# A change to a kernel

A Trainium2 kernel in Tile for eight cores. Each change is traced through the code before it is run; then its result is given, and at the end why.

## The inputs

From the reference program:

~~~python
kernel_name = 'mk_sandwich_d1_jaxref_r8_2a0493'
~~~

The reference program's inputs, by name, type and shape, before any split over the cores:

~~~text
L0_attn_x: bfloat16 [4, 512, 256]
L0_attn_Wq: bfloat16 [2048, 256]
L0_attn_Wkv: bfloat16 [256, 256]
L0_attn_Wkvh: bfloat16 [32, 256]
L0_attn_Wg: bfloat16 [32, 256]
L0_attn_Wout: bfloat16 [256, 2048]
L0_ffn_router: bfloat16 [256, 8]
L0_ffn_w_up_gate: bfloat16 [8, 256, 352]
L0_ffn_w_down: bfloat16 [8, 176, 256]
L0_ffn_shared_w_up_gate: bfloat16 [256, 1408]
L0_ffn_shared_w_down: bfloat16 [704, 256]
~~~

## The kernel

This version passes the check below.

~~~python
import numpy as np
import ml_dtypes
import concourse.bass as bass
import concourse.tile as tile
from concourse import mybir
BF = mybir.dt.bfloat16
F32 = mybir.dt.float32
AF = mybir.ActivationFunctionType
OP = mybir.AluOpType
AX = mybir.AxisListType
CAP = 640.0
ISQ = float(1.0 / np.sqrt(128.0))
def input_shard_spec():
    return {"L0_attn_x": (("core_a", "core_b"), None, None),
            "L0_attn_Wout": (None, ("core_a", "core_b", "hbm"))}
def _consts():
    inv = 10000.0 ** (-np.arange(0, 128, 2, dtype=np.float64) / 128)
    ang = np.arange(512)[None, :] * inv[:, None]
    cos = np.concatenate([np.cos(ang), np.cos(ang)], 0)
    sin = np.concatenate([-np.sin(ang), np.sin(ang)], 0)
    sel = np.zeros((128, 128))
    for e in range(8):
        sel[e, 16 * e:16 * e + 16] = 1.0
    tab = np.concatenate([cos, sin, sel], 1)
    coef = np.zeros((8, 128, 16))
    for p in range(8):
        for r in range(8):
            coef[p, :, r] = 1.0 if (r // 2) < (p // 2) else 0.0
            coef[p, :, 8 + r] = 1.0 if r == (p ^ 1) else 0.0
    f = lambda v: np.ascontiguousarray(v.astype(ml_dtypes.bfloat16))
    return f(tab), f(coef)
def kernel(tc: tile.TileContext, ins: dict, outs: list) -> None:
    nc = tc.nc
    tab, coef_np = _consts()
    tab_d = nc.inline_tensor(tab, name="rope_tab")
    coef_d = nc.inline_tensor(coef_np, name="coef_tab")
    x = ins["L0_attn_x"]
    out = outs[0]
    with tc.sbuf_pool(name="sb", bufs=1) as sb, tc.sbuf_pool(name="rot", bufs=3) as rot, \
            tc.psum_pool(name="ps", bufs=1) as ps, tc.manual_schedule():
        def T(shape, dt, name):
            return sb.tile(shape, dt, name=name)
        TAGBUFS = {"sa": 2, "sb": 1, "q": 1, "o": 3, "acc": 1}
        def bank(shape, dt, name, tag):
            return ps.tile(shape, dt, name=name, tag=tag, bufs=TAGBUFS[tag])
        def R(shape, dt, name):
            return rot.tile(shape, dt, name=name, tag=name)
        xk = T([128, 4, 256], BF, "xk")
        xr = x[0].rearrange("(j p) e -> p j e", p=128)
        nc.sync.dma_start(out=xk[:, 0:2, :], in_=xr[:, 0:2, :])
        nc.scalar.dma_start(out=xk[:, 2:4, :], in_=xr[:, 2:4, :])
        nc.scalar.preload_act_table_set("natural_log_exp_and_others")
        whg = T([64, 256], BF, "whg")
        wkv = T([128, 2, 256], BF, "wkv")
        nc.sync.dma_start(out=whg[0:32, :], in_=ins["L0_attn_Wg"][:, :])
        nc.scalar.dma_start(out=whg[32:64, :], in_=ins["L0_attn_Wkvh"][:, :])
        nc.sync.dma_start(out=wkv[:], in_=ins["L0_attn_Wkv"][:, :].rearrange("(b p) e -> p b e", p=128))
        cst = T([128, 1152], BF, "cst")
        wo = T([128, 2, 256], BF, "wo")
        wq = T([128, 16, 256], BF, "wq")
        for s in range(4):
            nc.sync.dma_start(out=wq[:, 4 * s:4 * s + 4, :],
                              in_=ins["L0_attn_Wq"][512 * s:512 * (s + 1), :].rearrange("(h p) e -> p h e", p=128))
            if s == 0:
                nc.sync.dma_start(out=cst[:], in_=tab_d[:, :])
                nc.sync.dma_start(out=wo[:], in_=ins["L0_attn_Wout"][:, :].rearrange("(b p) d -> p b d", p=128))
        cosk = cst[:, 0:512]
        sink = cst[:, 512:1024]
        sel = cst[0:8, 1024:1152]
        ones32 = T([128, 128], F32, "ones32")
        nc.vector.memset(ones32[:], 1.0)
        ones = T([128, 128], BF, "ones")
        nc.vector.memset(ones[:], 1.0)
        eps = T([128, 1], F32, "eps")
        nc.vector.memset(eps[:], 1e-5)
        ident = T([128, 128], BF, "ident")
        nc.gpsimd.affine_select(ident[:], ones[:], [[1, 128]], OP.is_equal, 0.0, base=0, channel_multiplier=-1)
        tri32 = T([128, 2, 128], F32, "tri32")
        nc.gpsimd.affine_select(tri32[:, 0, :], ones32[:], [[1, 128]], OP.is_gt, 0.0, base=0, channel_multiplier=-1)
        nc.gpsimd.affine_select(tri32[:, 1, :], ones32[:], [[1, 128]], OP.is_ge, 0.0, base=0, channel_multiplier=-1)
        cent = T([128, 2, 256], BF, "cent")
        nc.gpsimd.memset(cent[:], -1.0 / 256)
        for b in range(2):
            nc.gpsimd.tensor_scalar(cent[:, b, 128 * b:128 * (b + 1)], ident[:], 1.0, -1.0 / 256, OP.mult, OP.add)
        pid = nc.gpsimd.partition_id()
        c = pid % 2
        psel = T([128, 64], BF, "psel")
        nc.gpsimd.tensor_copy(psel[:].unsqueeze(2), ident[:].rearrange("p (i two) -> p i two", two=2)[:, :, bass.ds(c, 1)])
        mask = T([128, 64], BF, "mask")
        nc.gpsimd.tensor_copy(
            mask[:].unsqueeze(2), tri32[:, 1, :].rearrange("p (i two) -> p i two", two=2)[:, :, bass.ds(c, 1)])
        cq = T([128, 2, 256], BF, "cq")
        nc.gpsimd.tensor_copy(
            cq[:].unsqueeze(3), cst[:, 0:1024].rearrange("p (a i two) -> p a i two", a=2, two=2)[:, :, :, bass.ds(c, 1)])
        cosq, sinq = cq[:, 0, :], cq[:, 1, :]
        xq = T([128, 2, 256], BF, "xq")
        nc.gpsimd.dma_start(
            out=xq[:],
            in_=x[0].rearrange("(nb p two) e -> two p nb e", p=128, two=2)[bass.ds(c, 1)].rearrange("o p nb e -> p (o nb) e"))
        coef = T([128, 16], BF, "coef")
        nc.gpsimd.dma_start(out=coef[:], in_=coef_d[bass.ds(pid, 1), :, :].rearrange("o p f -> p (o f)"))
        vp = T([128, 4, 128], BF, "vp")
        vs = [T([128, 4, 130], BF, "vs%d" % h) for h in range(16)]
        for v in vs:
            nc.gpsimd.memset(v[:, :, 128:129], 1.0)
        wdum = T([128, 512], BF, "wdum")
        nc.vector.memset(wdum[:], 0.0)
        pt = []
        for i in range(4):
            p = T([128, 1280], BF, "pt%d" % i)
            nc.vector.memset(p[:, 256:320], 0.0)
            nc.vector.memset(p[:, 896:960], 0.0)
            pt.append(p)
        warm0 = bank([128, 512], F32, "warm", "acc")
        def dummy(n, tag=None):
            warm = warm0 if tag is None else bank([128, 512], F32, "warm", tag)
            for i in range(n):
                nc.tensor.matmul(warm[:], lhsT=wdum[:, 0:128], rhs=wdum[:], start=True, stop=True)
        wqT = [T([128, 2, 4, 128], BF, "wqT%d" % g) for g in range(4)]
        qrot = [T([128, 2, 256], BF, "qrot%d" % pr) for pr in range(8)]
        oTs = {}
        rl = T([128, 16, 2], F32, "rl")
        woT = T([128, 8, 512], BF, "woT")
        qstage = {}
        def wq_tr(g, tag):
            w_ps = bank([128, 2, 4, 128], BF, "wq_ps", tag)
            for hh in range(4):
                for k in range(2):
                    nc.tensor.transpose(w_ps[:, k, hh, :], wq[:, 4 * g + hh, 128 * k:128 * (k + 1)], ident[:])
            return w_ps
        def wq_ev(g, w_ps, eng):
            eng(wqT[g][:], w_ps[:])
        def q_proj(pr, tag="q"):
            q_ps = bank([128, 2, 256], F32, "q_ps", tag)
            for hh in range(2):
                for k in range(2):
                    nc.tensor.matmul(q_ps[:, hh, :], lhsT=wqT[pr // 2][:, k, 2 * (pr % 2) + hh, :], rhs=xqT[:, k, :],
                                     start=(k == 0), stop=(k == 1))
            q_sb = R([128, 2, 256], BF, "q_sb")
            nc.scalar.copy(q_sb[:], q_ps[:])
            q_sw = R([128, 2, 256], BF, "q_sw")
            nc.sync.dma_start(out=q_sw[0:64, :, :], in_=q_sb[64:128, :, :])
            nc.sync.dma_start(out=q_sw[64:128, :, :], in_=q_sb[0:64, :, :])
            qstage[pr] = (q_sb, q_sw)
        def q_rope(pr, add=nc.vector):
            bc = lambda t: t.unsqueeze(1).to_broadcast([128, 2, 256])
            q_sb, q_sw = qstage.pop(pr)
            qc = R([128, 2, 256], BF, "qc")
            nc.vector.tensor_tensor(qc[:], q_sb[:], bc(cosq), OP.mult)
            qs = R([128, 2, 256], BF, "qs")
            nc.vector.tensor_tensor(qs[:], q_sw[:], bc(sinq), OP.mult)
            add.tensor_tensor(qrot[pr][:], qc[:], qs[:], OP.add)
        def rstd(mv, n, name):
            rs = R([128, n], F32, "rs" + name)
            lnv = R([128, n], F32, "lnv" + name)
            nc.scalar.activation(lnv[:].unsqueeze(2), mv[:, :, 1:2], AF.Ln, bias=eps[:])
            nc.scalar.activation(rs[:], lnv[:], AF.Exp, scale=-0.5)
            return rs
        xl = T([128, 4, 256], BF, "xl")
        xkT = T([128, 2, 512], BF, "xkT")
        mvs, rss = [], []
        for half in range(2):
            st = R([128, 2, 6], F32, "stx")
            mv = R([128, 2, 2], F32, "mvx")
            for i in range(2):
                nc.vector.bn_stats(st[:, i, :], xk[:, 2 * half + i, :])
            for i in range(2):
                nc.vector.bn_aggr(mv[:, i, :], st[:, i, :])
            mvs.append(mv)
            rss.append(rstd(mv, 2, "x"))
        for j in range(4):
            nc.vector.tensor_scalar(xl[:, j, :], xk[:, j, :], mvs[j // 2][:, j % 2, 0:1], rss[j // 2][:, j % 2:j % 2 + 1],
                                    OP.subtract, OP.mult)
        dummy(7)
        wkvT_ps = bank([128, 2, 320], BF, "wkvT_ps", "sa")
        for k in range(2):
            nc.tensor.transpose(wkvT_ps[:, k, 256:320], whg[:, 128 * k:128 * (k + 1)], ident[0:64, 0:64])
            for b in range(2):
                nc.tensor.transpose(wkvT_ps[:, k, 128 * b:128 * (b + 1)], wkv[:, b, 128 * k:128 * (k + 1)], ident[:])
        wkvT = T([128, 2, 320], BF, "wkvT")
        nc.scalar.copy(wkvT[:], wkvT_ps[:])
        xT_ps = [bank([128, 2, 256], BF, "xT_ps%d" % i, "o" if i else "q") for i in range(2)]
        xq_ps = bank([128, 2, 256], F32, "xq_ps", "q")
        for j in range(4):
            for k in range(2):
                nc.tensor.transpose(xT_ps[j // 2][:, k, 128 * (j % 2):128 * (j % 2 + 1)], xl[:, j, 128 * k:128 * (k + 1)], ident[:])
            if j == 1:
                nc.scalar.copy(xkT[:, :, 0:256], xT_ps[0][:])
        nc.vector.tensor_copy(xkT[:, :, 256:512], xT_ps[1][:])
        for j in range(4):
            for k in range(2):
                nc.tensor.matmul(xq_ps[:, k, 64 * j:64 * j + 64], lhsT=xl[:, j, 128 * k:128 * (k + 1)], rhs=psel[:], start=True, stop=True)
        xqT = T([128, 2, 256], BF, "xqT")
        nc.scalar.copy(xqT[:], xq_ps[:])
        w0 = wq_tr(0, "sa")
        wq_ev(0, w0, nc.vector.tensor_copy)
        hd_ps = bank([128, 4, 64], F32, "hd_ps", "o")
        for j in range(4):
            for k in range(2):
                nc.tensor.matmul(hd_ps[:, j, :], lhsT=xkT[:, k, 128 * j:128 * (j + 1)], rhs=wkvT[:, k, 256:320],
                                 start=(k == 0), stop=(k == 1))
        ab = T([128, 4, 32], F32, "ab")
        nc.scalar.activation(ab[:], hd_ps[:, :, 0:32], AF.Abs)
        nc.scalar.activation(ab[:], ab[:], AF.Exp, scale=-1.0)
        nc.scalar.activation(ab[:], ab[:], AF.Ln, bias=ones32[:, 0:1])
        woTs = T([128, 512], BF, "woTs")
        woT_ps = bank([128, 2, 256], F32, "woT_ps", "o")
        for hh in range(2):
            for b in range(2):
                nc.tensor.matmul(woT_ps[:, hh, :], lhsT=wo[:, b, 128 * hh:128 * (hh + 1)], rhs=cent[:, b, :],
                                 start=(b == 0), stop=(b == 1))
        nc.vector.tensor_copy(woTs[:], woT_ps[:].rearrange("p a b -> p (a b)"))
        with tc.collective(replica_groups=[list(range(8))], shared_outs=[woT[:]], sems=1) as cc:
            (recv,) = cc.sems
            inc = cc.remote_dma_broadcast_einops(woT[:], woTs[:], remote_sem=recv, repeat="R p f -> S p R f")
            cc.wait_inc(recv, inc, acquire=[woT[:]])
        lf = T([128, 4, 32], F32, "lf")
        nc.vector.scalar_tensor_tensor(lf[:], hd_ps[:, :, 0:32], 0.0, ab[:], OP.min, OP.subtract)
        def prefix(dst, src, tri):
            nc.tensor.matmul(dst[:], lhsT=tri, rhs=src[:], start=True, stop=False, skip_group_check=True)
            for j in range(3):
                nc.tensor.matmul(dst[:, j + 1:4, :], lhsT=ones32[:], rhs=src[:, j:j + 1, :].to_broadcast([128, 3 - j, 32]),
                                 start=False, stop=(j == 2), skip_group_check=True)
        kp_ps = bank([128, 512], F32, "kp_ps", "sa")
        for k in range(2):
            nc.tensor.matmul(kp_ps[:], lhsT=wkvT[:, k, 0:128], rhs=xkT[:, k, :], start=(k == 0), stop=(k == 1))
        kc = T([128, 512], BF, "kc")
        ks = T([128, 512], BF, "ks")
        kr = T([128, 512], BF, "kr")
        nc.vector.tensor_tensor(kc[:], kp_ps[:], cosk, OP.mult)
        q0_ps = bank([128, 2, 256], F32, "q0_ps", "q")
        q0s_ps = bank([128, 2, 256], F32, "q0s_ps", "o")
        for hh in range(2):
            for k in range(2):
                nc.tensor.matmul(q0_ps[:, hh, :], lhsT=wqT[0][:, k, hh, :], rhs=xqT[:, k, :], start=(k == 0), stop=(k == 1))
        L_ps = bank([128, 4, 32], F32, "L_ps", "o")
        prefix(L_ps, lf, tri32[:, 0, :])
        ks_ps = bank([128, 512], F32, "ks_ps", "sa")
        for hf in range(2):
            for k in range(2):
                nc.tensor.matmul(ks_ps[64 * hf:64 * hf + 64, :], lhsT=wkvT[:, k, 64 - 64 * hf:128 - 64 * hf], rhs=xkT[:, k, :],
                                 start=(k == 0), stop=(k == 1))
        ce = T([128, 4, 32], F32, "ce")
        nc.scalar.activation(ce[:], L_ps[:], AF.Exp)
        q_proj(1, tag="acc")
        qc0 = R([128, 2, 256], BF, "qc")
        nc.vector.tensor_tensor(qc0[:], q0_ps[:], cosq.unsqueeze(1).to_broadcast([128, 2, 256]), OP.mult)
        av = T([128, 4, 32], F32, "av")
        nc.vector.tensor_tensor(av[:], ce[:], hd_ps[:, :, 32:64], OP.mult)
        kh_ps = bank([128, 4, 32], F32, "kh_ps", "o")
        for hh in range(2):
            for hf in range(2):
                for k in range(2):
                    nc.tensor.matmul(q0s_ps[64 * hf:64 * hf + 64, hh, :], lhsT=wqT[0][:, k, hh, 64 - 64 * hf:128 - 64 * hf],
                                     rhs=xqT[:, k, :], start=(k == 0), stop=(k == 1))
        prefix(kh_ps, av, tri32[:, 1, :])
        nc.vector.tensor_tensor(ks[:], ks_ps[:], sink, OP.mult)
        nc.vector.tensor_tensor(kr[:], kc[:], ks[:], OP.add)
        qs0 = R([128, 2, 256], BF, "qs")
        nc.vector.tensor_tensor(qs0[:], q0s_ps[:], sinq.unsqueeze(1).to_broadcast([128, 2, 256]), OP.mult)
        nc.gpsimd.tensor_tensor(qrot[0][:, 1, :], qc0[:, 1, :], qs0[:, 1, :], OP.add)
        nc.vector.tensor_tensor(qrot[0][:, 0, :], qc0[:, 0, :], qs0[:, 0, :], OP.add)
        khk = T([128, 4, 16], F32, "khk")
        nc.scalar.mul(khk[:], kh_ps[:, :, 0:16], ISQ)
        khv = T([128, 4, 16], F32, "khv")
        nc.vector.tensor_copy(khv[:], kh_ps[:, :, 16:32])
        def v_scale(h):
            for g in range(2):
                nc.gpsimd.tensor_tensor(vs[h][:, 2 * g:2 * g + 2, 0:128], vp[:, 2 * g:2 * g + 2, :],
                                        khv[:, 2 * g:2 * g + 2, h:h + 1].to_broadcast([128, 2, 128]), OP.mult)
        def scores(h):
            p = pt[h % 4]
            sa = bank([128, 448], F32, "sa", "sa")
            s2 = s2all[:, 256 * (h % 2):256 * (h % 2) + 192]
            dst = [sa[:, 0:256], sa[:, 256:448], s2[:, 0:128], s2[:, 128:192]]
            for j in range(4):
                nc.tensor.matmul(dst[j], lhsT=kr[:, 128 * j:128 * (j + 1)], rhs=qrot[h // 2][:, h % 2, 64 * j:256], start=True, stop=True)
            for j in range(4):
                nc.scalar.activation(p[:, 256 * j + 64 * j:256 * (j + 1)], dst[j], AF.Exp, scale=khk[:, j, h:h + 1])
        def mask_diag(h):
            diag = pt[h % 4][:].rearrange("p (j s) -> p j s", s=320)[:, :, 0:64]
            nc.vector.tensor_tensor(diag, diag, mask[:].unsqueeze(1).to_broadcast([128, 4, 64]), OP.mult)
        s2all = bank([128, 512], F32, "s2all", "sb")
        obank, osbs = {}, {}
        def pv(h, tag="o"):
            p = pt[h % 4]
            ob = bank([128, 512], F32, "o_ps", tag)
            o_ps = ob[:, 0:260].rearrange("p (a b) -> p a b", a=2)
            obank[h] = (o_ps, ob[:, 384:512].bitcast(BF).rearrange("p (a b) -> p a b", a=2))
            for nb in range(2):
                jm = 2 * nb + 2
                for j in range(jm):
                    nc.tensor.matmul(o_ps[:, nb, 0:129], lhsT=p[:, 256 * j + 128 * nb:256 * j + 128 * (nb + 1)],
                                     rhs=vs[h][:, j, 0:129], start=(j == 0), stop=(j == jm - 1))
        def pv_recip(h):
            nc.vector.reciprocal(rl[:, h, :].unsqueeze(2), obank[h][0][:, :, 128:129])
        def pv_norm(h):
            o_sb = R([128, 2, 128], BF, "o_sb")
            nc.vector.tensor_tensor(o_sb[:], obank[h][0][:, :, 0:128], rl[:, h, :].unsqueeze(2).to_broadcast([128, 2, 128]), OP.mult)
            osbs[h] = o_sb
        def o_tr(h):
            ot_ps = obank[h][1]
            o_sb = osbs.pop(h)
            for nb in range(2):
                nc.tensor.transpose(ot_ps[:, nb, :], o_sb[:, nb, :], ident[:])
            oT = R([128, 256], BF, "oT")
            nc.vector.tensor_copy(oT[:].rearrange("p (a b) -> p a b", a=2), ot_ps)
            oTs[h] = oT
        def w_out(h):
            oT = oTs.pop(h)
            for nb in range(2):
                nc.tensor.matmul(acc[:, nb, :], lhsT=oT[:, 128 * nb:128 * (nb + 1)],
                                 rhs=woT[:, h // 2, 256 * (h % 2):256 * (h % 2) + 256],
                                 start=(h == 0 and nb == 0), stop=(h == 15), skip_group_check=True)
        wrt = T([128, 2, 8], BF, "wrt")
        wsg = T([128, 2, 1472], BF, "wsg")
        nc.vector.memset(wsg[:, :, 1408:1472], 0.0)
        wgu = T([128, 2, 2, 8, 176], BF, "wgu")
        wgs = wgu[:].rearrange("p a k e (r c) -> p a k c (e r)", c=11)
        wsd = T([128, 6, 256], BF, "wsd")
        nc.vector.memset(wsd[64:128, 5, :], 0.0)
        wdn = T([128, 11, 256], BF, "wdn")
        wsg_r = ins["L0_ffn_shared_w_up_gate"][:, :].rearrange("(k p) m -> p k m", p=128)
        loads = [(wrt[:], ins["L0_ffn_router"][:, :].rearrange("(k p) e -> p k e", p=128)),
                 (wsg[:, 0, 0:1408], wsg_r[:, 0, :]), (wsg[:, 1, 0:1408], wsg_r[:, 1, :])]
        for k in range(2):
            for a in range(2):
                loads.append((wgu[:, a, k, :, :],
                              ins["L0_ffn_w_up_gate"][:, 128 * k:128 * (k + 1), 176 * a:176 * (a + 1)].rearrange("e p m -> p e m")))
        loads.append((wsd[:, 0:5, :], ins["L0_ffn_shared_w_down"][0:640, :].rearrange("(j p) d -> p j d", p=128)))
        loads.append((wsd[0:64, 5, :], ins["L0_ffn_shared_w_down"][640:704, :]))
        loads.append((wdn[:], ins["L0_ffn_w_down"][:, :, :].rearrange("e (r c) d -> (e r) c d", c=11)))
        trip = T([128, 128], BF, "trip")
        tri = T([128, 128], BF, "tri")
        ident32 = T([128, 128], F32, "ident32")
        xmv = T([128, 2, 2], F32, "xmv")
        xs, vx = xmv[:, :, 0:1], xmv[:, :, 1:2]
        xqc = T([128, 2, 256], F32, "xqc")
        for it in range(16):
            inr = lambda h: 0 <= h < 16
            scores(it)
            if it == 0:
                vp_ps = bank([128, 4, 128], F32, "vp_ps", "acc")
                for j in range(4):
                    for k in range(2):
                        nc.tensor.matmul(vp_ps[:, j, :], lhsT=xkT[:, k, 128 * j:128 * (j + 1)], rhs=wkvT[:, k, 128:256],
                                         start=(k == 0), stop=(k == 1))
                nc.vector.tensor_copy(vp[:], vp_ps[:])
                v_scale(0)
            for h in range(1, 4) if it == 0 else range(it + 3, min(it + 4, 16)):
                v_scale(h)
            if it == 0:
                acc = bank([128, 2, 256], F32, "acc_o", "acc")
            if it in (0, 1, 2):
                wtr = wq_tr(it + 1, "o" if it else "q")
                wq_ev(it + 1, wtr, nc.vector.tensor_copy)
            prs = {1: (2, 3), 2: (4,), 3: (5,), 5: (6,), 7: (7,)}.get(it, ())
            rp = {0: 1, 2: 2, 4: 3, 5: 4, 7: 5, 9: 6, 11: 7}.get(it)
            rope = rp is not None
            if rope and rp == 1:
                q_rope(rp)
            if inr(it - 1):
                mask_diag(it - 1)
            if inr(it - 2):
                pv(it - 2)
                pv_recip(it - 2)
            if inr(it - 3):
                o_tr(it - 3)
            if inr(it - 2):
                pv_norm(it - 2)
            if rope and rp > 1:
                q_rope(rp, nc.gpsimd if rp in (4,) else nc.vector)
            for pr in prs:
                q_proj(pr, "o" if pr == 3 else "q")
            if it in (12, 13):
                xst = R([128, 6], F32, "xst")
                nc.vector.bn_stats(xst[:], xq[:, it - 12, :])
                nc.vector.bn_aggr(xmv[:, it - 12, :], xst[:])
            if inr(it - 4):
                w_out(it - 4)
            if loads:
                d_, s_ = loads.pop(0)
                nc.sync.dma_start(out=d_, in_=s_)
        nc.gpsimd.tensor_copy(ident32[:], ident[:])
        nc.gpsimd.tensor_copy(trip[:].unsqueeze(1), tri32[:, bass.ds(c, 1), :])
        nc.gpsimd.tensor_copy(tri[:], tri32[:, 0, :])
        nc.gpsimd.tensor_tensor(xqc[:], xq[:], xs.to_broadcast([128, 2, 256]), OP.subtract)
        pv(14, "q")
        mask_diag(15)
        pv_recip(14)
        o_tr(13)
        pv_norm(14)
        w_out(12)
        pv(15, "sa")
        w_out(13)
        rlf = rl[:].rearrange("p a b -> p (a b)")
        okb = T([128, 2, 32], BF, "okb")
        fl_ps = bank([128, 32], F32, "fl_ps", "sa")
        pv_recip(15)
        nc.vector.tensor_scalar(okb[:, 0, :], rlf, 1e30, None, OP.is_lt)
        nc.vector.tensor_scalar(okb[:, 1, :], rlf, 1e-30, None, OP.is_gt)
        pv_norm(15)
        o_tr(14)
        for nb in range(2):
            nc.tensor.matmul(fl_ps[0:1, :], lhsT=ones[:, 0:1], rhs=okb[:, nb, :], start=(nb == 0), stop=(nb == 1))
        fl32 = T([1, 32], F32, "fl32")
        fl = T([1, 1], F32, "fl")
        nc.scalar.activation(fl32[:], fl_ps[0:1, :], AF.Copy, accum_out=fl[:])
        o_tr(15)
        w_out(14)
        w_out(15)
        flag = nc.values_load(fl[0:1, 0:1].bitcast(mybir.dt.int32))
        with tc.If(flag != 0x46000000):
            bias = T([128, 4, 256], F32, "bias")
            nc.vector.memset(bias[:], -1e30)
            for j in range(4):
                nc.vector.tensor_scalar(bias[:, j, 64 * j:64 * j + 64], mask[:], 1e30, -1e30, OP.mult, OP.add)
                if j < 3:
                    nc.vector.memset(bias[:, j, 64 * j + 64:256], 0.0)
            nc.tensor.matmul(acc[:].rearrange("p a b -> p (a b)"), lhsT=wdum[:, 0:128], rhs=wdum[:], start=True, stop=False,
                             skip_group_check=True)
            qh = T([128, 256], BF, "qh")
            vh = T([128, 4, 130], BF, "vh")
            kh = T([128, 4], F32, "kh")
            wh = T([128, 256], BF, "wh")
            t = T([128, 4, 256], F32, "t")
            tm = T([128, 2, 256], F32, "tm")
            mm = T([128, 2], F32, "mm")
            dm = T([128, 2, 128], F32, "dm")
            pe = T([128, 4, 256], BF, "pe")
            rr = T([128, 2], F32, "rr")
            oo = T([128, 2, 128], BF, "oo")
            ot = T([128, 2, 128], BF, "ot")
            nc.gpsimd.memset(vh[:, :, 128:129], 1.0)
            qall = T([128, 16, 256], BF, "qall")
            for pr in range(8):
                nc.gpsimd.tensor_copy(qall[:, 2 * pr:2 * pr + 2, :], qrot[pr][:])
            with tc.For_i(0, 16) as h:
                nc.gpsimd.tensor_copy(qh[:].unsqueeze(1), qall[:, bass.ds(h, 1), :])
                nc.gpsimd.tensor_tensor(vh[:, :, 0:128], vp[:], khv[:, :, bass.ds(h, 1)].to_broadcast([128, 4, 128]), OP.mult)
                nc.gpsimd.tensor_copy(kh[:].unsqueeze(2), khk[:, :, bass.ds(h, 1)])
                nc.gpsimd.tensor_copy(wh[:].unsqueeze(1),
                                      woT[:].rearrange("p r (two e) -> p (r two) e", two=2)[:, bass.ds(h, 1), :])
                for jj in range(2):
                    s_ps = bank([128, 2, 256], F32, "s_ps", "sa")
                    for j in range(2):
                        nc.tensor.matmul(s_ps[:, j, :], lhsT=kr[:, 256 * jj + 128 * j:256 * jj + 128 * j + 128], rhs=qh[:], start=True, stop=True)
                        nc.vector.scalar_tensor_tensor(t[:, 2 * jj + j, :], s_ps[:, j, :], kh[:, 2 * jj + j:2 * jj + j + 1],
                                                       bias[:, 2 * jj + j, :], OP.mult, OP.add)
                nc.vector.tensor_tensor(tm[:], t[:, 0:2, :], t[:, 2:4, :], OP.max)
                nc.vector.tensor_tensor(tm[:, 0, :], tm[:, 0, :], tm[:, 1, :], OP.max)
                mt_ps = bank([128, 2, 128], F32, "mt_ps", "q")
                for nb in range(2):
                    nc.tensor.transpose(mt_ps[:, nb, :], tm[:, 0, 128 * nb:128 * nb + 128], ident32[:])
                nc.vector.tensor_reduce(mm[:].unsqueeze(2), mt_ps[:], AX.X, OP.max)
                nc.vector.tensor_tensor(dm[:], ident32[:].unsqueeze(1).to_broadcast([128, 2, 128]),
                                        mm[:].unsqueeze(2).to_broadcast([128, 2, 128]), OP.mult)
                mb_ps = bank([128, 256], F32, "mb_ps", "q")
                nc.tensor.matmul(mb_ps[:], lhsT=ones32[:], rhs=dm[:].rearrange("p a b -> p (a b)"), start=True, stop=True)
                nc.vector.tensor_tensor(t[:], t[:], mb_ps[:].unsqueeze(1).to_broadcast([128, 4, 256]), OP.subtract)
                nc.scalar.activation(pe[:], t[:], AF.Exp)
                of_ps = bank([128, 2, 130], F32, "of_ps", "o")
                for nb in range(2):
                    for j in range(4):
                        nc.tensor.matmul(of_ps[:, nb, 0:129], lhsT=pe[:, j, 128 * nb:128 * nb + 128], rhs=vh[:, j, 0:129],
                                         start=(j == 0), stop=(j == 3))
                nc.vector.reciprocal(rr[:].unsqueeze(2), of_ps[:, :, 128:129])
                nc.vector.tensor_tensor(oo[:], of_ps[:, :, 0:128], rr[:].unsqueeze(2).to_broadcast([128, 2, 128]), OP.mult)
                ott_ps = bank([128, 2, 128], BF, "ott_ps", "q")
                for nb in range(2):
                    nc.tensor.transpose(ott_ps[:, nb, :], oo[:, nb, :], ident[:])
                nc.vector.tensor_copy(ot[:], ott_ps[:])
                for nb in range(2):
                    nc.tensor.matmul(acc[:, nb, :], lhsT=ot[:, nb, :], rhs=wh[:], start=False, stop=False, skip_group_check=True)
        y = T([128, 2, 256], F32, "y")
        def stats(src, name):
            st = R([128, 6], F32, "st" + name)
            mv = R([128, 1, 2], F32, "mv" + name)
            nc.vector.bn_stats(st[:], src)
            nc.vector.bn_aggr(mv[:, 0, :], st[:])
            return mv, rstd(mv, 1, name)
        yc = [T([128, 256], F32, "yc%d" % nb) for nb in range(2)]
        x2T_ps = [bank([128, 2, 128], F32, "x2T_ps%d" % nb, "sa") for nb in range(2)]
        x2T = [T([128, 2, 128], BF, "x2T%d" % nb) for nb in range(2)]
        x2Tl = [T([128, 2, 128], BF, "x2Tl%d" % nb) for nb in range(2)]
        dummy(10, "q")
        sta, mva, ra, cov, u, vy, ry = [[None] * 2 for _ in range(7)]
        def a_stats(nb):
            sta[nb] = R([128, 6], F32, "sta")
            nc.vector.bn_stats(sta[nb][:], acc[:, nb, :])
        def a_aggr(nb):
            mva[nb] = R([128, 1, 2], F32, "mva")
            nc.vector.bn_aggr(mva[nb][:, 0, :], sta[nb][:])
            ra[nb] = rstd(mva[nb], 1, "a")
        def a_cov(nb):
            cov[nb] = R([128, 1], F32, "cov")
            junk = R([128, 256], BF, "junk")
            nc.vector.scalar_tensor_tensor(junk[:], acc[:, nb, :], 2.0 / 256, xqc[:, nb, :], OP.mult, OP.mult, accum_out=cov[nb][:])
        def y_u(nb):
            u[nb] = R([128, 1], F32, "u")
            nc.vector.scalar_tensor_tensor(u[nb][:], mva[nb][:, 0, 1:2], ra[nb][:], cov[nb][:], OP.mult, OP.add)
        def y_var(nb):
            vy[nb] = R([128, 1, 2], F32, "vy")
            nc.vector.scalar_tensor_tensor(vy[nb][:, 0, 1:2], u[nb][:], ra[nb][:], vx[:, nb, :], OP.mult, OP.add)
            ry[nb] = rstd(vy[nb], 1, "y")
        def y_c(nb):
            nc.vector.scalar_tensor_tensor(yc[nb][:], acc[:, nb, :], ra[nb][:], xqc[:, nb, :], OP.mult, OP.add)
        def x2_mm(nb):
            dg = R([128, 128], F32, "dg")
            nc.vector.tensor_scalar(dg[:], ident32[:], ry[nb][:], None, OP.mult)
            for k in range(2):
                nc.tensor.matmul(x2T_ps[nb][:, k, :], lhsT=yc[nb][:, 128 * k:128 * (k + 1)], rhs=dg[:], start=True, stop=True)
        def x2_ev(nb):
            nc.vector.tensor_copy(x2T[nb][:], x2T_ps[nb][:])
        a_stats(0)
        a_aggr(0)
        a_cov(0)
        a_stats(1)
        y_u(0)
        a_aggr(1)
        y_var(0)
        a_cov(1)
        y_c(0)
        y_u(1)
        x2_mm(0)
        dummy(1, "q")
        y_var(1)
        y_c(1)
        nc.scalar.preload_act_table_set("silu_and_others")
        for nb in range(2):
            nc.gpsimd.tensor_tensor(y[:, nb, :], yc[nb][:], xs[:, nb, :].to_broadcast([128, 256]), OP.add)
        hs = [[T([128, 2, 128], BF, "hs%d_%d" % (i, nb)) for i in range(3)] for nb in range(2)]
        hr = [[T([128, 2, 128], BF, "hr%d_%d" % (i, nb)) for i in range(6)] for nb in range(2)]
        wbc = T([128, 256], BF, "wbc")
        gtags = ["o", "q", "o", "sa", "o", "sa"]
        gn = [0]
        def gate_up(nb, chunks, lhs):
            gu = bank([128, 2, 2, 128], F32, "gu", gtags[gn[0] % 6])
            gn[0] += 1
            for i, ch in enumerate(chunks):
                for a in range(2):
                    for k in range(2):
                        nc.tensor.matmul(gu[:, i, a, :], lhsT=lhs(a, k, ch), rhs=x2T[nb][:, k, :], start=(k == 0), stop=(k == 1))
            n = len(chunks)
            sg = R([128, 2, 128], BF, "sg")
            nc.scalar.activation(sg[:, 0:n, :], gu[:, 0:n, 0, :], AF.Silu)
            return gu[:, 0:n, 1, :], sg[:, 0:n, :]
        def lhs_s(a, k, ch):
            return wsg[:, k, 704 * a + 128 * ch:704 * a + 128 * ch + 128]
        def lhs_r(a, k, ch):
            return wgs[:, a, k, ch, :]
        def shared(nb, p):
            up, sg = gate_up(nb, (2 * p, 2 * p + 1), lhs_s)
            nc.vector.tensor_tensor(hs[nb][p][:], sg, up, OP.mult)
        def wbc_b(nb, n):
            return wbc[:, 128 * nb:128 * (nb + 1)].unsqueeze(1).to_broadcast([128, n, 128])
        def routed(nb, p, scaled, eng=nc.vector):
            n = 2 if p < 5 else 1
            up, sg = gate_up(nb, range(2 * p, 2 * p + n), lhs_r)
            if scaled:
                eng.tensor_tensor(sg, sg, wbc_b(nb, n), OP.mult)
            nc.vector.tensor_tensor(hr[nb][p][:, 0:n, :], sg, up, OP.mult)
        def scale(nb, p, eng):
            n = 2 if p < 5 else 1
            eng.tensor_tensor(hr[nb][p][:, 0:n, :], hr[nb][p][:, 0:n, :], wbc_b(nb, n), OP.mult)
        def down_s(nb):
            for jc in range(6):
                nc.tensor.matmul(accf[nb][:], lhsT=hs[nb][jc // 2][:, jc % 2, :], rhs=wsd[:, jc, :], start=(jc == 0), stop=False)
        def down_r(nb, order):
            for p in order:
                for ch in range(2 * p, min(2 * p + 2, 11)):
                    nc.tensor.matmul(accf[nb][:], lhsT=hr[nb][p][:, ch % 2, :], rhs=wdn[:, ch, :], start=False,
                                     stop=(p == order[-1] and ch in (2 * p + 1, 10)))
        x2_mm(1)
        for nb in range(2):
            x2_ev(nb)
            nc.vector.tensor_tensor(x2Tl[nb][:], x2T_ps[nb][:], x2T[nb][:], OP.subtract)
        shared(0, 0)
        shared(0, 1)
        lg_ps = bank([128, 2, 8], F32, "lg_ps", "o")
        for nb in range(2):
            for i, t in enumerate((x2T[nb], x2Tl[nb])):
                for k in range(2):
                    nc.tensor.matmul(lg_ps[:, nb, :], lhsT=t[:, k, :], rhs=wrt[:, k, :], start=(i + k == 0), stop=(i + k == 2))
        lg = T([128, 2, 8], F32, "lg")
        nc.vector.tensor_copy(lg[:], lg_ps[:])
        top = T([128, 2, 8], F32, "top")
        for nb in range(2):
            nc.vector.max(top[:, nb, :], lg[:, nb, :])
        selm = T([128, 2, 8], BF, "selm")
        nc.vector.tensor_tensor(selm[:], lg[:], top[:, :, 1:2].to_broadcast([128, 2, 8]), OP.is_ge)
        every = T([128, 8, 16], BF, "every")
        with tc.collective(replica_groups=[list(range(8))], shared_outs=[every[:]], sems=1) as cc:
            (recv,) = cc.sems
            inc = cc.remote_dma_broadcast_einops(every[:], selm[:].rearrange("p a b -> p (a b)"), remote_sem=recv, repeat="R p f -> S p R f")
            cc.wait_inc(recv, inc, acquire=[every[:]])
        selp = T([128, 2, 8], BF, "selp")
        wev = T([128, 8, 16], BF, "wev")
        wsum = T([128, 16], BF, "wsum")
        def capacity():
            nc.gpsimd.tensor_copy(selp[:].rearrange("p a b -> p (a b)").unsqueeze(1).unsqueeze(1),
                                  every[:].rearrange("p (b two) f -> p b two f", two=2)[:, bass.ds(pid // 2, 1), bass.ds(1 - c, 1), :])
            nc.vector.tensor_tensor(wev[:], every[:], coef[:, 0:8].unsqueeze(2).to_broadcast([128, 8, 16]), OP.mult)
            with nc.allow_low_precision("counts up to 8"):
                nc.vector.tensor_reduce(wsum[:], wev[:].rearrange("p r f -> p f r"), AX.X, OP.add)
        def positions():
            pos_ps = bank([128, 2, 8], F32, "pos_ps", "o")
            flat = pos_ps[:].rearrange("p a b -> p (a b)")
            kw = dict(stop=False, skip_group_check=True)
            nc.tensor.matmul(pos_ps[:], lhsT=tri[:], rhs=selm[:], start=True, **kw)
            nc.tensor.matmul(pos_ps[:, 1, :], lhsT=ones[:], rhs=selm[:, 0, :], start=False, **kw)
            for a in range(2):
                nc.tensor.matmul(pos_ps[:], lhsT=ones[:], rhs=wsum[:, 8 * a:8 * a + 8].unsqueeze(1).to_broadcast([128, 2, 8]),
                                 start=False, **kw)
            nc.tensor.matmul(pos_ps[:, 1, :], lhsT=ones[:], rhs=selp[:, 0, :], start=False, **kw)
            nc.tensor.matmul(pos_ps[:], lhsT=trip[:], rhs=selp[:], start=False, stop=True, skip_group_check=True)
            cwk = T([128, 2, 8, 16], BF, "cwk")
            rep16 = lambda t: t.unsqueeze(3).to_broadcast([128, 2, 8, 16])
            nc.vector.scalar_tensor_tensor(cwk[:], rep16(pos_ps[:]), CAP, rep16(cw[:]), OP.is_lt, OP.mult)
            return cwk
        def combine(cwk):
            wbc_ps = bank([128, 256], F32, "wbc_ps", "o")
            for nb in range(2):
                nc.tensor.matmul(wbc_ps[:, 128 * nb:128 * (nb + 1)], lhsT=cwk[:, nb, :, :].rearrange("p e r -> p (e r)"),
                                 rhs=ident[:], start=True, stop=True)
            nc.vector.tensor_copy(wbc[:], wbc_ps[:])
        shared(0, 2)
        routed(0, 0, False)
        routed(0, 1, False)
        th = T([128, 2, 1], F32, "th")
        nc.gpsimd.tensor_tensor(th[:], top[:, :, 0:1], top[:, :, 1:2], OP.subtract)
        nc.scalar.activation(th[:], th[:], AF.Tanh, scale=0.5)
        w2 = T([128, 2, 1], F32, "w2")
        nc.gpsimd.tensor_scalar(w2[:], th[:], -0.5, 0.5, OP.mult, OP.add)
        first = T([128, 2, 8], F32, "first")
        nc.vector.tensor_tensor(first[:], lg[:], top[:, :, 0:1].to_broadcast([128, 2, 8]), OP.is_ge)
        cw = T([128, 2, 8], F32, "cw")
        nc.gpsimd.tensor_tensor(cw[:], selm[:], w2[:].to_broadcast([128, 2, 8]), OP.mult)
        nc.gpsimd.tensor_tensor(first[:], first[:], th[:].to_broadcast([128, 2, 8]), OP.mult)
        nc.gpsimd.tensor_tensor(cw[:], cw[:], first[:], OP.add)
        for p in range(2, 4):
            routed(0, p, False)
        accf = [bank([128, 256], F32, "accf%d" % nb, "sb" if nb else "acc") for nb in range(2)]
        capacity()
        routed(0, 4, False)
        routed(0, 5, False)
        shared(1, 0)
        s11 = gate_up(1, (2, 3), lhs_s)
        cwk = positions()
        nc.vector.tensor_tensor(hs[1][1][:], s11[1], s11[0], OP.mult)
        s12 = gate_up(1, (4, 5), lhs_s)
        combine(cwk)
        r10 = gate_up(1, (0, 1), lhs_r)
        down_s(0)
        for p in (2, 3):
            scale(0, p, nc.vector)
        nc.vector.tensor_tensor(hs[1][2][:], s12[1], s12[0], OP.mult)
        for p in (4, 5):
            scale(0, p, nc.vector)
        nc.vector.tensor_tensor(hr[1][0][:], r10[1], r10[0], OP.mult)
        for p in (0, 1):
            scale(0, p, nc.gpsimd)
        scale(1, 0, nc.gpsimd)
        down_r(0, (2, 3, 4, 5, 0, 1))
        half = T([128, 1], F32, "half")
        nc.gpsimd.memset(half[:], -0.5)
        z = T([128, 2, 256], F32, "z")
        zo = T([128, 2, 256], BF, "zo")
        out_r = out.rearrange("b (nb p two) e -> nb p b two e", p=128, two=2)
        allz = [T([128, 8, 256], BF, "allz%d" % nb) for nb in range(2)]
        def norm(nb):
            st = R([128, 6], F32, "stf")
            mv = R([128, 1, 2], F32, "mvf")
            nc.vector.bn_stats(st[:], accf[nb][:])
            nc.vector.bn_aggr(mv[:, 0, :], st[:])
            if nb:
                rs = rstd(mv, 1, "f")
            else:
                rs = R([128, 1], F32, "rsp")
                nc.gpsimd.tensor_tensor(rs[:], mv[:, 0, 1:2], eps[:], OP.add)
                nc.gpsimd.tensor_tensor(rs[:], rs[:], half[:], OP.pow)
            nc.vector.tensor_scalar(z[:, nb, :], accf[nb][:], mv[:, 0, 0:1], None, OP.subtract)
            return rs
        def send(nb, rs):
            nc.vector.scalar_tensor_tensor(zo[:, nb, :], z[:, nb, :], rs[:], y[:, nb, :], OP.mult, OP.add)
            with tc.collective(replica_groups=[list(range(8))], shared_outs=[allz[nb][:]], sems=1) as cc:
                inc = cc.remote_dma_broadcast_einops(allz[nb][:], zo[:, nb, :], remote_sem=cc.sems[0], repeat="R p f -> S p R f")
                cc.wait_inc(cc.sems[0], inc, acquire=[allz[nb][:]])
            for hf in range(2):
                eng = nc.sync if hf == 0 or nb == 0 else nc.scalar
                eng.dma_start(out=out_r[nb][:, 2 * hf:2 * hf + 2, :, :],
                              in_=allz[nb][:, 4 * hf:4 * hf + 4, :].rearrange("p (b two) e -> p b two e", two=2))
        rs0 = norm(0)
        routed(1, 1, True)
        send(0, rs0)
        routed(1, 2, True)
        routed(1, 3, True)
        routed(1, 4, True, nc.gpsimd)
        routed(1, 5, True)
        nc.scalar.preload_act_table_set("natural_log_exp_and_others")
        down_s(1)
        down_r(1, (0, 1, 2, 3, 4, 5))
        send(1, norm(1))
~~~

## The check

Each version is built for the chip and then run in the instruction-level simulator with its race detector on. The run must end, and the outputs must be finite and agree with the reference within bounds. A version can fail by a data race, a semaphore race, a deadlock, NaN or inf, wrong values, a read of memory that it has not written, or a refusal by the build. The simulator fills memory that was never written with NaN and refuses most reads of bytes that still belong to an earlier tile. Tile gives a tile its slot at its first write; tiles of one tag take their slots in the order in which the code first writes them, while other ready work may be reordered; a deadlock over slots is found when the kernel is built. The race detector takes semaphore waits and drains, with what follows from them, as order. Queue order serves between TensorE's matmuls and transposes, except in the row-tile case below; on another engine it does not order a compute instruction's write after an earlier compute instruction's read, whatever the distance. It also counts as data races, when nothing orders them, two engines on one PSUM bank and 32-partition quadrant, reads included; two matmuls from different row tiles of one tiling mode into one bank and quadrant; and two Pool instructions in which different Q7 cores both read or both write the same 16 partitions, the cores being counted from each operand's start partition. A wait on an engine's compute instruction covers its earlier compute instructions. Most reads of SBUF or PSUM bytes last written under another tensor's name are refused, padding included.

## Change 1, to the kernel above

~~~diff
--- before.py
+++ after.py
@@ -3,6 +3,7 @@
 import concourse.bass as bass
 import concourse.tile as tile
 from concourse import mybir
+from concourse.libnrt import PhysicalAddress, get_dma_mask_from_physical, logical_to_physical_core_id
 BF = mybir.dt.bfloat16
 F32 = mybir.dt.float32
 AF = mybir.ActivationFunctionType
@@ -683,21 +684,29 @@
             return rs
         def send(nb, rs):
             nc.vector.scalar_tensor_tensor(zo[:, nb, :], z[:, nb, :], rs[:], y[:, nb, :], OP.mult, OP.add)
-            with tc.collective(replica_groups=[list(range(8))], shared_outs=[allz[nb][:]], sems=1) as cc:
-                inc = cc.remote_dma_broadcast_einops(allz[nb][:], zo[:, nb, :], remote_sem=cc.sems[0], repeat="R p f -> S p R f")
-                cc.wait_inc(cc.sems[0], inc, acquire=[allz[nb][:]])
+            for arm in tc.SwitchCoreId([mybir.EngineType.Pool]):
+                base = arm.logical - arm.logical % 8
+                core = [PhysicalAddress.from_phys(logical_to_physical_core_id(base + r, arm.node_id_4), node_id=arm.node_id_4)
+                        for r in range(8)]
+                masks = [get_dma_mask_from_physical(pa.phys, core[0].phys) for pa in core]
+                r = arm.logical % 8
+                cc.remote_dma(allz[nb][:, r, :], zo[:, nb, :], remote_sem=cc.sems[nb], pid=core[0].pnc, routing_id=core[0].rid,
+                              dma_engine_mask=masks[r])
+                if r == 0:
+                    cc.wait_inc(cc.sems[nb], sum(bin(m).count("1") for m in masks), acquire=[allz[nb][:]])
             for hf in range(2):
                 eng = nc.sync if hf == 0 or nb == 0 else nc.scalar
                 eng.dma_start(out=out_r[nb][:, 2 * hf:2 * hf + 2, :, :],
                               in_=allz[nb][:, 4 * hf:4 * hf + 4, :].rearrange("p (b two) e -> p b two e", two=2))
-        rs0 = norm(0)
-        routed(1, 1, True)
-        send(0, rs0)
-        routed(1, 2, True)
-        routed(1, 3, True)
-        routed(1, 4, True, nc.gpsimd)
-        routed(1, 5, True)
-        nc.scalar.preload_act_table_set("natural_log_exp_and_others")
-        down_s(1)
-        down_r(1, (0, 1, 2, 3, 4, 5))
-        send(1, norm(1))
+        with tc.collective(replica_groups=[list(range(8))], shared_outs=[allz[0][:], allz[1][:]], sems=2) as cc:
+            rs0 = norm(0)
+            routed(1, 1, True)
+            send(0, rs0)
+            routed(1, 2, True)
+            routed(1, 3, True)
+            routed(1, 4, True, nc.gpsimd)
+            routed(1, 5, True)
+            nc.scalar.preload_act_table_set("natural_log_exp_and_others")
+            down_s(1)
+            down_r(1, (0, 1, 2, 3, 4, 5))
+            send(1, norm(1))
~~~

### Trace

1. The diff, in its order.
 - Import hunk: adds `PhysicalAddress`, `get_dma_mask_from_physical` and `logical_to_physical_core_id`. No buffer is touched.
 - `send`, transfer: the eight-way broadcast from `zo[:, nb, :]` into `allz[nb]` becomes a `cc.remote_dma` inside `tc.SwitchCoreId([mybir.EngineType.Pool])`. It uses slice `allz[nb][:, r, :]`, semaphore `cc.sems[nb]`, target `core[0]` and `masks[r]`.
 - `send`, wait: `cc.wait_inc` stands under `if r == 0:`, with the popcount sum of eight masks.
 - `send`, output: the two `dma_start` lines are context and stay unconditional.
 - Tail: one collective with `shared_outs=[allz[0][:], allz[1][:]]` and `sems=2` encloses `norm(0)` to `send(1, norm(1))`.
 - No pool tag, PSUM bank or tile size changes.

2. Does `cc` resolve inside `send`? `send` is defined before the last `with ... as cc`, but it is called only inside that block. `cc` is a local of `kernel`, closed over by `send`, so the call sees the newest binding. `r` is bound in `send` itself, and its comprehension has its own `r`. The `r` of other functions is untouched. This closes by Python scoping.

3. Shapes. `zo` is `[128, 2, 256]` BF, so `zo[:, nb, :]` is [128, 256]. `allz[nb]` is `[128, 8, 256]`, so `allz[nb][:, r, :]` is [128, 256]. Both are SBUF and BF, 512 bytes per partition, with the partition in dim 0. Arm 0 writes slice 0, arm 3 writes slice 3 and arm 7 writes slice 7. The eight slices are disjoint. No DMA names PSUM and no cast occurs, so the operands agree.

4. Semaphores on the target. For `nb = 0` all eight arms name `cc.sems[0]`; for `nb = 1` they name `cc.sems[1]`. Can the second send satisfy the first wait? The old code opened a collective with `sems=1` per send; the new one takes two semaphores, so the streams stay apart.
   The threshold is `sum(bin(m).count("1") for m in masks)`, all eight senders together. If each enabled engine gives one increment, only complete arrival reaches it. The Trainium skill's DMA page says each participating engine's final ordered write counts its own data, and that only the full count means landed. The mask helpers' bodies are left out, so the popcount of one mask is not known. The threshold sums the same masks that the transfers receive.

5. Can a sender start before the target is ready? `shared_outs` now names both tiles in one block. The collective's entry handshake is not printed. Each `allz[nb]` has a unique name in pool `sb` with `bufs=1`, and its only earlier appearance is the `T(...)` call. No old reader of it exists on the target, so an early write meets no stale access in the printed lines.

6. Source hazards. `zo[:, 0, :]` is written by VectorE through `scalar_tensor_tensor`, then read by the remote DMA. `zo[:, 1, :]` is another slice, and no later line rewrites either. Tile orders the write before the DMA, and no write after a pending read arises here.

7. Work moved into the collective. `routed(1, 1..5)`, `down_s(1)` and `down_r(1, ...)` now stand inside the block, in their former order. `accf[1]` keeps tag `sb`, and `gate_up` keeps its tag sequence from `gtags`. The second send needs `norm(1)`, which needs no remote data from the first, so no circular wait over `allz` appears.

8. Who writes `allz` on each core? Trial core, logical 0: `base = 0`, `r = 0`, and the destination is `pid=core[0].pnc, routing_id=core[0].rid`, which is itself. Logical 3: `base = 0`, `r = 3`, destination core 0 again. Logical 7: `r = 7`, destination core 0. All eight arms write core 0's copy, and none names cores 1 to 7.
   The removed call had `repeat="R p f -> S p R f"`, which filled slice R in every receiver S. Its removal takes away the only writer of `allz` on seven cores.

9. Who reads it there? After the arms, without a core test:
   `eng.dma_start(out=out_r[nb][:, 2 * hf:2 * hf + 2, :, :], in_=allz[nb][:, 4 * hf:4 * hf + 4, :]...)`.
   On core 3 with `nb = 0, hf = 0` this reads slices 0 to 3, 2048 bytes in each of 128 partitions. No local instruction and no remote sender has written them. `hf = 1` reads slices 4 to 7 in the same state, and `nb = 1` repeats both. Core 3 also skips `cc.wait_inc`, since `r == 0` is false, but a wait would change nothing because no data is addressed to it.
   Could an earlier fill supply those bytes? No memset names `allz`, and the tile shares no slot with another name. The contents on cores 1 to 7 are therefore the unwritten fill, NaN, and the DMA carries it into their `out`.

10. Does core 0 stand? Its DMA source is acquired by `wait_inc`, and all eight slices are addressed to it. Its result would be the former one. Whether the check looks at the `out` of every core is not printed; `input_shard_spec` names inputs only. An unwritten read on seven cores is itself listed among the failures.

11. Weighing. Semaphores, scoping, shapes and source reuse close on the printed lines, apart from the unseen mask helpers. The standing fault is the unconditional output DMA on cores 1 to 7, certain on every schedule. It is met as a read of never-written `allz`, before NaN in `out` is compared. The likely result is a failure by unwritten read. NaN in the output is the neighbouring reading, and a pass remains possible if only core 0's output counts and the copy of unwritten bytes is tolerated.

Verdict before the run: it reads memory that it has not written, or goes out of bounds (chance of passing: 36 in 100).

### Result

The version read memory that it had not written, or went out of bounds.

~~~text
concourse.bass_interp.WorkerFailure: Worker process crashed during simulation: 3 (exit code 1), 6 (exit code 1), 8 (exit code 1)
Worker 3 raised RuntimeError: Attempt to read data for sbuf tensor allz0_1425 (id: 248) accessed memory that's uninitialized
(The other workers' errors are in this exception's `raised`, and on stderr.)
~~~

## Trying a fix

Steps 8 and 9 found this: `allz0_1425` is `allz[0]`, sent by every arm to `core[0]` alone, yet read on all cores. The message names workers 3, 6 and 8. Since `out` was formerly written whole on each core, each arm must send to all eight and expect eight senders.

~~~diff
--- before.py
+++ after.py
@@ -689,10 +689,10 @@
                 core = [PhysicalAddress.from_phys(logical_to_physical_core_id(base + r, arm.node_id_4), node_id=arm.node_id_4)
                         for r in range(8)]
-                masks = [get_dma_mask_from_physical(pa.phys, core[0].phys) for pa in core]
                 r = arm.logical % 8
-                cc.remote_dma(allz[nb][:, r, :], zo[:, nb, :], remote_sem=cc.sems[nb], pid=core[0].pnc, routing_id=core[0].rid,
-                              dma_engine_mask=masks[r])
-                if r == 0:
-                    cc.wait_inc(cc.sems[nb], sum(bin(m).count("1") for m in masks), acquire=[allz[nb][:]])
+                masks = [get_dma_mask_from_physical(pa.phys, core[r].phys) for pa in core]
+                for dst in core:
+                    cc.remote_dma(allz[nb][:, r, :], zo[:, nb, :], remote_sem=cc.sems[nb], pid=dst.pnc, routing_id=dst.rid,
+                                  dma_engine_mask=get_dma_mask_from_physical(core[r].phys, dst.phys))
+                cc.wait_inc(cc.sems[nb], sum(bin(m).count("1") for m in masks), acquire=[allz[nb][:]])
             for hf in range(2):
                 eng = nc.sync if hf == 0 or nb == 0 else nc.scalar
~~~

Every core now receives slices 0 to 7 in both tiles and acquires each tile before its two output DMAs. The count sums the masks of the eight senders towards the receiving core, the same pairs as the transfers use. The new risk is in helpers not printed: one increment per mask bit, and masks valid for every pair. Eight sends per arm may also meet a limit. A pass is the likelier end. Chance of passing: 77 in 100.

The patched version passed the check.

The run confirms that sends to all eight cores remove the unwritten read; it was not run on a chip. The patch cures the fault and keeps the Pool arms and the single collective with two semaphores, but gives up the gather to core 0 alone. "each arm must send to all eight" is too strong: an `out` DMA on core 0 alone would also avoid the read, and which outputs count is not printed. That the masks fit every pair rested on helpers left out.

## Why change 1 failed

Most reads of never-written memory are refused, as that of `allz0_1425` was; the rule comes from the check. Before the change the eight-way broadcast filled every core's `allz[nb]`, and the count that each core's `wait_inc` announced held the output DMAs until the data had landed. Afterwards no arriving data held them on seven cores: a reader after the join waits for the largest count of any arm, but the join itself pads the lower ones up to it, so on those cores the wait is met with nothing written.

On a chip (not run) the seven cores would store leftover SBUF bytes in their outputs. Whether anyone reads those outputs is not printed, so harm is unclear.

The trace in hindsight. The forecast was right, by the real cause. Step 8 decided it by tracing three arms to core 0, and step 9 by the unconditional output DMA.

Step 9's "a wait would change nothing because no data is addressed to it" is false: it is right that no data would come, but a count announced on core 3 would never arrive either, so its output DMA would wait for ever and the failure would be a deadlock instead of an unwritten read. Step 9's end, that the DMA carries NaN into `out`, is not what the simulator did either: it refused the read itself, as step 11 expected.

Step 4 rested on the unseen mask helpers and step 5 on the unprinted handshake. The patched version sums masks in the same way and keeps the one collective, and its run raised no objection to either. Step 10's doubt, whether every core's `out` counts, stays open: the patched version fills all eight.

To carry over. When a broadcast to all cores becomes a send to one core, check each unconditional read of the receiving buffer on the cores that are no longer sent to.
